# A change to a kernel

A Trainium2 kernel in raw Bass. Each change is traced through the code before it is run; then its result is given, and at the end why.

## The inputs

From the reference program:

~~~python
kernel_name = 'mk_sandwich_d1_jaxref_r4_3a0c24'
~~~

The reference program's inputs, by name, type and shape:

~~~text
L0_attn_x: float32 [16, 1024, 256]
L0_attn_Wq: float32 [256, 256]
L0_attn_Wk: float32 [256, 256]
L0_attn_Wv: float32 [256, 256]
L0_attn_Wo: float32 [256, 256]
L0_attn_lambda_q1: float32 [8]
L0_attn_lambda_k1: float32 [8]
L0_attn_lambda_q2: float32 [8]
L0_attn_lambda_k2: float32 [8]
L0_attn_subln_g: float32 [16]
L0_ffn_gate_w: float32 [32, 256]
L0_ffn_gate_b: float32 [32]
L0_ffn_w1: float32 [32, 257, 1024]
L0_ffn_w2: float32 [32, 1025, 256]
~~~

## The kernel

This version passes the check below. Parts that the changes do not touch are left out, as marked.

~~~python
import math
from contextlib import ExitStack
import numpy as np
import concourse.bass as bass
from concourse import mybir
F32 = mybir.dt.float32
BF16 = mybir.dt.bfloat16
ALU = mybir.AluOpType
ACT = mybir.ActivationFunctionType
AX = mybir.AxisListType
P = 128
S, D = 1024, 256
HEADS, HD = 16, 8
QKH = 2 * HEADS
VD = 2 * HD
EXPERTS, HIDDEN, TOPK = 32, 1024, 8
TILES = S // P
KC = D // P
HALF = S // 2
PARTS = 3
# ... lines 21 to 25 left out
EPS = 1e-5
THETA = 0.0001
SWAP = [i ^ 1 for i in range(32)]
def stack_loads(queue, q_scr, k_scr, first_head, q_stack, k_stack, loaded):
    heads_q = q_scr[bass.ds(first_head, QUAD)].rearrange("(pair c) r d s -> c (r d) pair s", c=2)
    heads_k = k_scr[bass.ds(first_head, QUAD)].rearrange("(pair c) r d s -> c (r d) pair s", c=2)
    for c in range(2):
        row = STACK * c
        for parts in (3, 2, 1):
            rows = parts * HD
            queue.dma_start(q_stack[row:row + rows, :, :], heads_q[c, 0:rows]).then_inc(loaded, 16)
            row += rows
        row = STACK * c
        for part, copies in enumerate((3, 2, 1)):
            for _ in range(copies):
                queue.dma_start(k_stack[row:row + HD, :, c, :],
                                heads_k[c, part * HD:(part + 1) * HD]).then_inc(loaded, 16)
                row += HD
STACK_DMAS = 2 * (3 + 6)
def clear_stacks(engine, q_stack, k_stack, v, attn_t, zeros, cleared):
    engine.memset(k_stack[:], 0.0).then_inc(cleared, 1)
    engine.memset(v[:, :, :, VD * TILES:], 1.0).then_inc(cleared, 1)
    engine.memset(attn_t[:], 0.0).then_inc(cleared, 1)
    engine.memset(zeros[:], 0.0).then_inc(cleared, 1)
    engine.wait_ge(cleared, 4)
    shifts = slice(PRODUCTS, PRODUCTS + 2 * PARTS)
    engine.memset(k_stack[PRODUCTS:PRODUCTS + PARTS, :, :, 0, :], 1.0).then_inc(cleared, 1)
    engine.memset(k_stack[shifts, :, :, 1, :], 1.0).then_inc(cleared, 1)
    engine.wait_ge(cleared, 6)
    engine.memset(k_stack[PRODUCTS:PRODUCTS + PARTS, :, :, 1, :], 0.0).then_inc(cleared, 1)
    engine.wait_ge(cleared, CLEARED)
CLEARED = 7
class Build:
    def __init__(self, nc, io, batches):
        self.nc, self.io, self.B = nc, io, batches
        def scratch(name, shape, dtype):
            return nc.dram_tensor(name, shape, dtype).ap()
        b = batches
        self.q_scr = scratch("q_parts", (b * QKH, PARTS, HD, S), BF16)
        self.k_scr = scratch("k_parts", (b * QKH, PARTS, HD, S), BF16)
        self.v_scr = scratch("v_tiles", (b * HEADS, P, VD * TILES), F32)
        self.max_scr = scratch("max_parts", (b * QKH // QUAD, PARTS, QUAD, S), BF16)
        self.attn_scr = scratch("attention", (b * D, S), F32)
        self.x1_scr = scratch("x1", (b * S, D), F32)
        self.pick_scr = scratch("picked", (b * EXPERTS, S), F32)
# ... lines 71 to 76 stand in the diff
            def sem(name):
                return ctx.enter_context(nc.semaphore("pr_" + name))
# ... lines 79 to 124 stand in the diff
                            x_loaded[u], 16)
                    for ch in range(CHUNKS):
                        scr = self.q_scr if ch < KC else self.k_scr
                        heads = P // HD
# ... lines 129 to 295 stand in the diff
        BUFS = 4
        AHEAD = 2
        GROUPS = 2 * TILES
        LAG = 2
        HEAD = 8
        HALVES = 2 * 2 * GROUPS
        SLOTS = 3
        E_BUFS = 8
        E_GROUPS = E_BUFS // 2
        TRIES = QUAD * TILES
        BLK = 32
        BLOCKS = HALF // BLK
        ROW_DMAS = 3
        loops = quads // BUFS - 1
        with ExitStack() as ctx:
            def sb(name, shape, dt=F32):
                return ctx.enter_context(nc.sbuf_tensor("at_" + name, shape, dt))
            def sem(name):
                return ctx.enter_context(nc.semaphore("at_" + name))
            q_stack, k_stack = sb("q_stack", [P, BUFS, 2, S], BF16), sb("k_stack", [P, BUFS, 2, 2, S], BF16)
            v = sb("v", [P, BUFS, 2, 2 * VD * TILES])
            e = sb("e", [P, E_BUFS, S])
            largest, largest_t = sb("largest", [P, 2, TRIES]), sb("largest_t", [P, BLK])
            zeros, negated, rest = sb("zeros", [P, BLK]), sb("negated", [P, BLK]), sb("rest", [P, BLK])
            parts = sb("parts", [P, PARTS, BLK], BF16)
# ... lines 321 to 325 left out
            sixteen_eps, minus_half = sb("sixteen_eps", [P, BLOCKS]), sb("minus_half", [P, BLOCKS])
            out = sb("out", [P, 2, HALF])
            lam_in, lam_prod = sb("lam_in", [P, 4, HD]), sb("lam_prod", [P, 2, HD])
            lam_dot, lam_exp, neg_lam = sb("lam_dot", [P, 2]), sb("lam_exp", [P, 2]), sb("neg_lam", [P, 1])
            ps_e = ctx.enter_context(nc.psum_tensor("at_ps_e", [P, SLOTS, HALF], F32))
            ps_m = ctx.enter_context(nc.psum_tensor("at_ps_m", [P, 2, S], F32))
            ps_o = ctx.enter_context(nc.psum_tensor("at_ps_o", [P, HALF], F32))
            cleared, lam_loaded, lam_dots, lam_exps = sem("cleared"), sem("lam_loaded"), sem("lam_dots"), sem("lam_exps")
            lam_done, lam_step, pool_set = sem("lam_done"), sem("lam_step"), sem("pool_set")
            stacks_loaded = [sem(f"stacks_loaded{u}") for u in range(BUFS)]
            rows_loaded = [sem(f"rows_loaded{u}") for u in range(BUFS)]
# ... lines 337 to 340 left out
            max_stored, inverse_done, attn_done, out_done = (sem("max_stored"), sem("inverse_done"), sem("attn_done"),
                                                             sem("out_done"))
            out_stored, pool_step = [sem("out_stored0"), sem("out_stored1")], sem("pool_step")
            SPLIT_STEPS, FINISH_STEPS = 4, 10
            block = ctx.enter_context(nc.Block())
            @block.sync
            def _(sp):
# ... lines 348 to 365 left out
                def store(n, u):
                    sp.wait_ge(out_done, n + 1)
                    for g in range(QUAD):
                        rows = self.attn_scr[bass.ds(2 * VD * n + VD * (g // 2), VD)]
                        sp.dma_start(rows[:, (g % 2) * HALF:(g % 2 + 1) * HALF],
                                     out[32 * g:32 * g + VD, u % 2]).then_inc(out_stored[u % 2], 16)
# ... lines 372 to 390 left out
            def _(pool):
# ... lines 392 to 395 left out
                def split(n, base):
                    pool.wait_ge(max_turned, n + 1)
                    nc.gpsimd.tensor_tensor(negated[:], zeros[:], largest_t[:], ALU.subtract).then_inc(pool_step, 1)
                    if not (isinstance(n, int) and n == 0):
                        pool.wait_ge(max_stored, 16 * (P // BLK) * n)
                    nc.gpsimd.tensor_tensor(parts[:, 0], zeros[:], largest_t[:], ALU.subtract).then_inc(pool_step, 1)
                    pool.wait_ge(pool_step, base + 2)
                    nc.gpsimd.tensor_tensor(rest[:], negated[:], parts[:, 0], ALU.subtract).then_inc(pool_step, 1)
                    pool.wait_ge(pool_step, base + 3)
                    nc.gpsimd.tensor_tensor(parts[:, 1], rest[:], zeros[:], ALU.add).then_inc(pool_step, 1)
                    pool.wait_ge(pool_step, base + 4)
                    nc.gpsimd.tensor_tensor(parts[:, 2], rest[:], parts[:, 1], ALU.subtract).then_inc(split_done, 1)
# ... lines 408 to 600 left out
        nc, io, B = self.nc, self.io, self.B
# ... lines 602 to 605 left out
        turns = B // TURN
        BANKS = TILES // 2
        SIDE = TILES // 2
# ... lines 609 to 611 left out
            def sb(name, shape, dt=F32):
                return ctx.enter_context(nc.sbuf_tensor("ro_" + name, shape, dt))
            def sem(name):
                return ctx.enter_context(nc.semaphore("ro_" + name))
            ident = sb("ident", [P, P])
            wo_in, wo = sb("wo_in", [P, KC, D]), sb("wo", [P, KC, D])
            gain, gate_w, gate_b = sb("gain", [P, 1]), sb("gate_w", [P, KC, EXPERTS]), sb("gate_b", [ROWS, 1])
            eps, minus_half, zeros = sb("eps", [P, TILES]), sb("minus_half", [P, TILES]), sb("zeros", [P, TILES])
            attn = sb("attn", [P, 2, KC, S])
            x_in = sb("x_in", [P, 2, TILES, D])
            y_stats, y_mv = sb("y_stats", [P, TILES, 6]), sb("y_mv", [P, TILES, 2])
            y_var, y_rstd = sb("y_var", [P, TILES]), sb("y_rstd", [P, TILES])
# ... lines 624 to 627 left out
            xn = sb("xn", [P, TURN, TILES, D])
            xn_t = sb("xn_t", [P, PAIR, KC, S])
# ... lines 630 to 638 left out
            const_loaded, pool_set, wo_done = sem("const_loaded"), sem("pool_set"), sem("wo_done")
            attn_loaded, x_loaded = [sem("attn_loaded0"), sem("attn_loaded1")], [sem("x_loaded0"), sem("x_loaded1")]
            y_done, y_var_done, y_rstd_done = sem("y_done"), sem("y_var_done"), sem("y_rstd_done")
            z_done, x1_done, x_var_done, x_rstd_done = sem("z_done"), sem("x1_done"), sem("x_var_done"), sem("x_rstd_done")
# ... lines 643 to 648 left out
            passed, pe_passed = sem("passed"), sem("pe_passed")
# ... lines 650 to 922 left out
    def experts(self):
        nc, io, B = self.nc, self.io, self.B
# ... lines 925 to 927 left out
        with ExitStack() as ctx:
            def sb(name, shape, dt=F32):
                return ctx.enter_context(nc.sbuf_tensor("ex_" + name, shape, dt))
            def sem(name):
                return ctx.enter_context(nc.semaphore("ex_" + name))
            ident, one_hot = sb("ident", [P, P]), sb("one_hot", [EXPERTS, EXPERTS, 32])
# ... lines 934 to 939 left out
            ps_t = ctx.enter_context(nc.psum_tensor("ex_ps_t", [P, JC, P], F32))
            ps_o = ctx.enter_context(nc.psum_tensor("ex_ps_o", [P, HALF], F32))
            const_loaded = sem("const_loaded")
            w1_loaded, w2_loaded = [sem("w1_loaded0"), sem("w1_loaded1")], [sem("w2_loaded0"), sem("w2_loaded1")]
            staged, h_done, gelu_done, t_done, t_copied = (sem("staged"), sem("h_done"), sem("gelu_done"), sem("t_done"),
                                                           sem("t_copied"))
            o_done, o_copied, stored = sem("o_done"), sem("o_copied"), [sem("stored0"), sem("stored1")]
# ... lines 947 to 991 left out
            def _(dve):
                dve.sem_inc(o_copied, 1)
                with dve.Fori(0, quads // 2) as i:
                    for u in range(2):
                        q = 2 * i + u
                        dve.wait_ge(t_done, q + 1 + 1)
                        dve.wait_ge(o_done, q + 2)
                        nc.vector.tensor_copy(hidden_t[:], ps_t[:]).then_inc(t_copied, 1)
                        dve.wait_ge(o_done, q + 1 + 2)
                        dve.wait_ge(stored[u], 64 * i + 64)
                        nc.vector.tensor_copy(out[:, u], ps_o[:, 0:D]).then_inc(o_copied, 1)
            @block.tensor
            def _(pe):
                pe.sem_inc(h_done, 2)
                pe.sem_inc(o_done, 2)
                pe.sem_inc(t_done, 1)
                pe.wait_ge(const_loaded, 64)
                with pe.Fori(0, quads // 2) as i:
                    for u in range(2):
# ... lines 1011 to 1013 left out
                        for half in range(2):
                            cols = slice(half * HALF, (half + 1) * HALF)
                            for k in range(KC + 1):
                                for j in range(4):
                                    out_j = ps_h[32 * j:32 * j + 32, cols]
                                    if k < KC:
                                        last = nc.tensor.matmul(out_j, tokens[:, u, k, j], w1[:, u, j, k, cols],
                                                                start=(k == 0), stop=False, tile_position=(0, 32 * j))
                                    else:
                                        last = nc.tensor.matmul(out_j, own[:, u, j], b1[:, cols], start=False, stop=True,
                                                                tile_position=(0, 32 * j))
                        last.then_inc(h_done, 1)
                        pe.wait_ge(gelu_done, q + 1)
                        for k in range(JC):
                            last = nc.tensor.transpose(ps_t[:, k], hidden[:, k * P:(k + 1) * P], ident[:])
                        last.then_inc(t_done, 1)
                        pe.wait_ge(t_copied, q + 1)
                        pe.wait_ge(w2_loaded[u], 64 * (i + 1))
                        pe.wait_ge(o_copied, q + 1)
                        for k in range(JC + 1):
                            for j in range(4):
                                out_j = ps_o[32 * j:32 * j + 32, 0:D]
                                if k < JC:
                                    last = nc.tensor.matmul(out_j, hidden_t[:, k, 32 * j:32 * j + 32], w2[:, u, j, k],
                                                            start=(k == 0), stop=False, tile_position=(0, 32 * j))
                                else:
                                    last = nc.tensor.matmul(out_j, own[:, u, j], b2[:], start=False, stop=True,
                                                            tile_position=(0, 32 * j))
# ... lines 1042 to 1134 stand in the diff
    b.project()
    b.attend()
    with nc.sbuf_tensor("merged_t", [P, KC, EXPERTS, 32], F32) as merged_t:
        b.merged_t = merged_t
        b.route()
        b.experts()
    b.scatter()
def constants():
    pos = np.arange(S, dtype=np.float32)[:, None]
    freq = np.float32(1.0) / np.float32(THETA) ** (np.float32(2.0) * np.arange(HD // 2, dtype=np.float32) / np.float32(HD))
    angle = (pos * freq).astype(np.float64)
    cos = np.repeat(np.cos(angle).T, 2, axis=0)
    sin = np.repeat(np.sin(angle).T, 2, axis=0)
    sin[0::2] *= -1.0
    return {
        "ident": np.eye(P, dtype=np.float32),
        "cos": np.tile(cos, (P // HD, 1)).astype(np.float32),
        "sin": np.tile(sin, (P // HD, 1)).astype(np.float32),
        "one_hot": np.repeat(np.eye(EXPERTS, dtype=np.float32)[:, :, None], 32, axis=2),
# ... lines 1154 to 1158 left out
def kernel(**inputs):
# ... lines 1160 to 1165 left out
    io = {name: nc.dram_tensor(f"in_{name}", a.shape, mybir.dt.from_np(a.dtype), kind="ExternalInput").ap()
          for name, a in arrays.items()}
    batches = arrays["x"].shape[0]
    io["out"] = nc.dram_tensor("out", (batches, S, D), F32, kind="ExternalOutput").ap()
# ... lines 1170 to 1172 left out
~~~

## The check

Each version is built for the chip and then run in the instruction-level simulator with its race detector on. The run must end, and the outputs must be finite and agree with the reference within bounds. A version can fail by a data race, a semaphore race, a deadlock, NaN or inf, wrong values, a read of memory that it has not written, or a refusal by the build. The simulator fills memory that was never written with NaN and refuses most reads of bytes that still belong to an earlier tile.

## Change 1, to the kernel above

~~~diff
--- before.py
+++ after.py
@@ -71,6 +71,9 @@
         self.o_scr = scratch("expert_out", (b * EXPERTS, D), F32)
     def project(self):
         nc, io, B = self.nc, self.io, self.B
+        CHUNKS = 2 * KC
+        RING = CHUNKS
+        pairs = B // 2
         with ExitStack() as ctx:
             def sb(name, shape, dt=F32):
                 return ctx.enter_context(nc.sbuf_tensor("pr_" + name, shape, dt))
@@ -79,46 +82,56 @@
             ident = sb("ident", [P, P])
             cos, sin = sb("cos", [P, S]), sb("sin", [P, S])
             w = sb("w", [P, KC, 3, D])
-            eps = sb("eps", [P, 1])
+            eps, minus_half, zeros = sb("eps", [P, TILES]), sb("minus_half", [P, TILES]), sb("zeros", [P, TILES])
             x_in = sb("x_in", [P, 2, TILES, D])
             stats, mean_var = sb("stats", [P, TILES, 6]), sb("mean_var", [P, TILES, 2])
-            std, rstd = sb("std", [P, TILES]), sb("rstd", [P, TILES])
+            var, rstd = sb("var", [P, TILES]), sb("rstd", [P, TILES])
+            shift, bias = sb("shift", [P, TILES]), sb("bias", [P, TILES])
             xn = sb("xn", [P, TILES, D])
             xn_t = sb("xn_t", [P, 2, KC, S])
             swapped, by_cos, by_sin = sb("swapped", [P, 2, S]), sb("by_cos", [P, 2, S]), sb("by_sin", [P, 2, S])
             rotated, rest = sb("rotated", [P, 2, S]), sb("rest", [P, 2, S])
-            parts = sb("parts", [P, 2, PARTS, S], BF16)
+            parts = sb("parts", [P, RING, PARTS, S], BF16)
             v_out = sb("v_out", [P, 2, HEADS * VD * TILES])
             ps_t = ctx.enter_context(nc.psum_tensor("pr_ps_t", [P, 2, HALF], F32))
             ps_q = ctx.enter_context(nc.psum_tensor("pr_ps_q", [P, 2, S], F32))
             ps_v = ctx.enter_context(nc.psum_tensor("pr_ps_v", [P, 2, 2 * D], F32))
-            const_loaded, eps_set = sem("const_loaded"), sem("eps_set")
+            const_loaded, pool_set = sem("const_loaded"), sem("pool_set")
             x_loaded = [sem("x_loaded0"), sem("x_loaded1")]
-            var_ready, std_ready, xn_ready = sem("var_ready"), sem("std_ready"), sem("xn_ready")
+            var_done, rstd_done, xn_ready = sem("var_done"), sem("rstd_done"), sem("xn_ready")
             t_done, t_copied = sem("t_done"), sem("t_copied")
             q_done, q_read = sem("q_done"), sem("q_read")
             v_done, v_copied = sem("v_done"), sem("v_copied")
-            swap_done, sin_done, rest_done, part3_done = (sem("swap_done"), sem("sin_done"), sem("rest_done"),
-                                                          sem("part3_done"))
-            parts_stored = [sem("parts_stored0"), sem("parts_stored1")]
+            swap_done, sin_done, add_done, rest_done = sem("swap_done"), sem("sin_done"), sem("add_done"), sem("rest_done")
+            part1_done, part2_done, part3_done = sem("part1_done"), sem("part2_done"), sem("part3_done")
+            parts_stored = [sem(f"parts_stored{j}") for j in range(RING)]
             v_stored = [sem("v_stored0"), sem("v_stored1")]
-            dve_step = sem("dve_step")
+            dve_step, pool_step, passed = sem("dve_step"), sem("pool_step"), sem("passed")
             x = io["x"].rearrange("b (t p) d -> b p t d", p=P)
-            CHUNKS = 2 * KC
             CONSTS = 6
-            passed = sem("passed")
             block = ctx.enter_context(nc.Block())
+            def batches(eng, slot, drain):
+                def pair(i, first, last):
+                    for u in range(2):
+                        for ch in range(CHUNKS):
+                            slot(2 * i + u, i, u, ch, lambda lag: not first or CHUNKS * u + ch >= lag, not last or u == 0)
+                pair(0, True, pairs == 1)
+                if pairs > 2:
+                    with eng.Fori(1, pairs - 1) as i:
+                        pair(i, False, False)
+                if pairs > 1:
+                    pair(pairs - 1, False, True)
+                drain()
             @block.sync
             def _(sp):
+                sp.dma_start(x_in[:, 0], x[0]).then_inc(x_loaded[0], 16)
                 sp.dma_start(ident[:], io["ident"]).then_inc(const_loaded, 16)
-                sp.dma_start(x_in[:, 0], x[0]).then_inc(x_loaded[0], 16)
                 for j, name in enumerate(("Wq", "Wk", "Wv")):
                     sp.dma_start(w[:, :, j, :], io[name].rearrange("(k p) n -> p k n", p=P)).then_inc(const_loaded, 16)
                 sp.dma_start(cos[:], io["cos"]).then_inc(const_loaded, 16)
                 sp.dma_start(sin[:], io["sin"]).then_inc(const_loaded, 16)
                 sp.dma_start(x_in[:, 1], x[1]).then_inc(x_loaded[1], 16)
-                def batch(i, u, more):
-                    n = 2 * i + u
+                def batch(n, u, more):
                     if more:
                         sp.wait_ge(xn_ready, n + 1)
                         sp.dma_start(x_in[:, u], x[bass.ds(n + 2, 1)].rearrange("o p t d -> (o p) t d")).then_inc(
@@ -129,167 +142,204 @@
                         sp.wait_ge(part3_done, CHUNKS * n + ch + 1 + 2)
                         dst = scr[bass.ds(n * QKH + (ch % KC) * heads, heads)]
                         for r in range(PARTS):
-                            sp.dma_start(dst[:, r], parts[:, ch % 2, r, :]).then_inc(parts_stored[ch % 2], 16)
-                    sp.wait_ge(v_copied, CHUNKS * n + TILES // 2 + 2)
+                            sp.dma_start(dst[:, r], parts[:, ch, r, :]).then_inc(parts_stored[ch], 16)
+                    sp.wait_ge(v_copied, CHUNKS * (n + 1) + 2)
                     sp.dma_start(self.v_scr[bass.ds(n * HEADS, HEADS)].rearrange("h p m -> p h m"),
                                  v_out[:, u].rearrange("p (h m) -> p h m", h=HEADS)).then_inc(v_stored[u], 16)
-                if B > 2:
-                    with sp.Fori(0, B // 2 - 1) as i:
+                if pairs > 1:
+                    with sp.Fori(0, pairs - 1) as i:
                         for u in range(2):
-                            batch(i, u, True)
+                            batch(2 * i + u, u, True)
                 for u in range(2):
-                    batch(B // 2 - 1, u, False)
+                    batch(B - 2 + u, u, False)
+                for j in range(RING):
+                    sp.wait_ge(parts_stored[j], 16 * PARTS * (B + 1))
                 for u in range(2):
-                    sp.wait_ge(parts_stored[u], 16 + 16 * PARTS * 2 * B)
-                    sp.wait_ge(v_stored[u], 16 + 16 * (B // 2))
+                    sp.wait_ge(v_stored[u], 16 * (pairs + 1))
             @block.gpsimd
             def _(pool):
-                nc.gpsimd.memset(eps[:], EPS).then_inc(eps_set, 1)
+                nc.gpsimd.memset(eps[:], EPS).then_inc(pool_set, 1)
+                nc.gpsimd.memset(minus_half[:], -0.5).then_inc(pool_set, 1)
+                nc.gpsimd.memset(zeros[:], 0.0).then_inc(pool_set, 1)
+                pool.wait_ge(pool_set, 3)
                 pool.sem_inc(sin_done, 2)
                 pool.sem_inc(part3_done, 2)
+                def scale(m):
+                    pool.wait_ge(var_done, m + 1)
+                    nc.gpsimd.tensor_tensor(var[:], mean_var[:, :, 1], eps[:], ALU.add).then_inc(pool_step, 1)
+                    pool.wait_ge(pool_step, 3 * m + 1)
+                    if not (isinstance(m, int) and m == 0):
+                        pool.wait_ge(xn_ready, m)
+                    nc.gpsimd.tensor_tensor(rstd[:], var[:], minus_half[:], ALU.pow).then_inc(pool_step, 1)
+                    pool.wait_ge(pool_step, 3 * m + 2)
+                    nc.gpsimd.tensor_tensor(shift[:], mean_var[:, :, 0], rstd[:], ALU.mult).then_inc(pool_step, 1)
+                    pool.wait_ge(pool_step, 3 * m + 3)
+                    nc.gpsimd.tensor_tensor(bias[:], zeros[:], shift[:], ALU.subtract).then_inc(rstd_done, 1)
+                def third_part(c, ch):
+                    pool.wait_ge(part2_done, c + 1)
+                    nc.gpsimd.tensor_tensor(parts[:, ch, 2], rest[:, ch % 2], parts[:, ch, 1], ALU.subtract).then_inc(
+                        part3_done, 1)
+                def slot(n, i, u, ch, has, more):
+                    c = CHUNKS * n + ch
+                    if ch == 1 and more:
+                        scale(n + 1)
+                    pool.wait_ge(swap_done, c + 1)
+                    pool.wait_ge(add_done, c - 1 + 2)
+                    nc.gpsimd.tensor_tensor(by_sin[:, ch % 2], swapped[:, ch % 2], sin[:], ALU.mult).then_inc(sin_done, 1)
+                    if has(3):
+                        third_part(c - 3, (ch - 3) % RING)
+                def drain():
+                    for c in range(CHUNKS * B - 3, CHUNKS * B):
+                        third_part(c, c % RING)
+                scale(0)
                 pool.wait_ge(const_loaded, 16 * CONSTS)
-                def times_sin(n, ch):
-                    c = CHUNKS * n + ch
-                    pool.wait_ge(swap_done, c + 1)
-                    pool.wait_ge(rest_done, c - 1 + 2)
-                    nc.gpsimd.tensor_tensor(by_sin[:, ch % 2], swapped[:, ch % 2], sin[:], ALU.mult).then_inc(sin_done, 1)
-                def third_part(n, ch):
-                    c = CHUNKS * n + ch
-                    pool.wait_ge(rest_done, c + 1 + 2)
-                    nc.gpsimd.tensor_tensor(parts[:, ch % 2, 2], rest[:, ch % 2], parts[:, ch % 2, 1],
-                                            ALU.subtract).then_inc(part3_done, 1)
-                with pool.Fori(0, B) as n:
-                    for ch in range(0, CHUNKS, 2):
-                        for j in range(2):
-                            times_sin(n, ch + j)
-                        for j in range(2):
-                            third_part(n, ch + j)
+                batches(pool, slot, drain)
             @block.scalar
             def _(act):
-                act.wait_ge(eps_set, 1)
                 act.sem_inc(t_copied, 2)
                 act.sem_inc(v_copied, 2)
                 for u in range(2):
                     act.sem_inc(v_stored[u], 16)
-                with act.Fori(0, B // 2) as i:
-                    for u in range(2):
-                        n = 2 * i + u
-                        act.wait_ge(var_ready, n + 1)
-                        nc.scalar.activation(std[:], mean_var[:, :, 1], ACT.Sqrt, bias=eps[:]).then_inc(std_ready, 1)
-                        act.wait_ge(v_done, 4 * (n - 1) + 8)
-                        for j in range(4):
-                            act.wait_ge(t_done, 4 * n + j + 1 + 1)
-                            nc.scalar.copy(xn_t[:, u, j % KC, (j // KC) * HALF:(j // KC + 1) * HALF],
-                                           ps_t[:, j % 2]).then_inc(t_copied, 1)
+                for j in range(RING):
+                    act.sem_inc(parts_stored[j], 16 * PARTS)
+                def normalise(m, u):
+                    act.wait_ge(rstd_done, m + 1)
+                    if not (isinstance(m, int) and m == 0):
+                        act.wait_ge(t_done, TILES // 2 * m)
+                    for t in range(TILES):
+                        last = nc.scalar.activation(xn[:, t], x_in[:, u, t], ACT.Identity, bias=bias[:, t:t + 1],
+                                                    scale=rstd[:, t:t + 1])
+                    last.then_inc(xn_ready, 1)
+                def copy_transposed(m, u, j):
+                    if j == 0:
+                        act.wait_ge(v_done, CHUNKS * (m - 1) + 8)
+                    act.wait_ge(t_done, 4 * m + j + 1)
+                    nc.scalar.copy(xn_t[:, u, j % KC, (j // KC) * HALF:(j // KC + 1) * HALF], ps_t[:, j % 2]).then_inc(
+                        t_copied, 1)
+                def first_part(c, n, ch):
+                    act.wait_ge(add_done, c + 1 + 2)
+                    act.wait_ge(parts_stored[ch], 16 * PARTS * (n + 1))
+                    nc.scalar.copy(parts[:, ch, 0], rotated[:, ch % 2]).then_inc(part1_done, 1)
+                def second_part(c, ch):
+                    act.wait_ge(rest_done, c + 1 + 2)
+                    nc.scalar.copy(parts[:, ch, 1], rest[:, ch % 2]).then_inc(part2_done, 1)
+                def slot(n, i, u, ch, has, more):
+                    c = CHUNKS * n + ch
+                    if has(1):
+                        first_part(c - 1, n if ch else n - 1, (ch - 1) % RING)
+                    if has(2):
+                        second_part(c - 2, (ch - 2) % RING)
+                    if ch == 2 and more:
+                        for j in range(2):
+                            copy_transposed(n + 1, 1 - u, j)
+                    if ch == 0:
                         act.wait_ge(v_stored[u], 16 * i + 16)
-                        v_view = v_out[:, u].rearrange("p (m k) -> p k m", k=TILES)
-                        for pr in range(TILES // 2):
-                            act.wait_ge(v_done, 4 * n + pr + 1 + 8)
-                            nc.scalar.copy(v_view[:, 2 * pr:2 * pr + 2, :],
-                                           ps_v[:, pr % 2].rearrange("p (k m) -> p k m", k=2)).then_inc(v_copied, 1)
+                    act.wait_ge(v_done, CHUNKS * n + ch + 1 + 8)
+                    v_view = v_out[:, u].rearrange("p (m k) -> p k m", k=TILES)
+                    nc.scalar.copy(v_view[:, 2 * ch:2 * ch + 2, :],
+                                   ps_v[:, ch % 2].rearrange("p (k m) -> p k m", k=2)).then_inc(v_copied, 1)
+                    if ch == 1 and more:
+                        normalise(n + 1, 1 - u)
+                    if ch == 2 and more:
+                        for j in range(2, 4):
+                            copy_transposed(n + 1, 1 - u, j)
+                def drain():
+                    c = CHUNKS * B
+                    first_part(c - 1, B - 1, (c - 1) % RING)
+                    second_part(c - 2, (c - 2) % RING)
+                    second_part(c - 1, (c - 1) % RING)
+                normalise(0, 0)
+                for j in range(4):
+                    copy_transposed(0, 0, j)
+                batches(act, slot, drain)
             @block.vector
             def _(dve):
                 dve.sem_inc(q_read, 2)
+                dve.sem_inc(add_done, 2)
                 dve.sem_inc(rest_done, 2)
-                for u in range(2):
-                    dve.sem_inc(parts_stored[u], 16)
-                dve.wait_ge(const_loaded, 16 * CONSTS)
-                def norm(i, u, steps):
-                    n = 2 * i + u
+                def statistics(m, i, u):
                     dve.wait_ge(x_loaded[u], 16 * (i + 1))
                     for t in range(TILES):
                         last = nc.vector.bn_stats(stats[:, t], x_in[:, u, t])
                     last.then_inc(dve_step, 1)
-                    dve.wait_ge(dve_step, steps + 1)
+                    dve.wait_ge(dve_step, m + 1)
+                    if not (isinstance(m, int) and m == 0):
+                        dve.wait_ge(rstd_done, m)
                     dve.sem_inc(passed, 1)
                     for t in range(TILES):
                         last = nc.vector.bn_aggr(mean_var[:, t], stats[:, t])
-                    last.then_inc(var_ready, 1)
-                    dve.wait_ge(std_ready, n + 1)
-                    nc.vector.reciprocal(rstd[:], std[:]).then_inc(dve_step, 1)
-                    dve.wait_ge(dve_step, steps + 2)
-                    dve.wait_ge(t_done, 4 * n + 1)
-                    for t in range(TILES):
-                        last = nc.vector.tensor_scalar(xn[:, t], x_in[:, u, t], mean_var[:, t, 0:1], rstd[:, t:t + 1],
-                                                       ALU.subtract, ALU.mult)
-                    last.then_inc(xn_ready, 1)
-                def swap(n, ch):
+                    last.then_inc(var_done, 1)
+                def add(c, ch):
+                    dve.wait_ge(sin_done, c + 1 + 2)
+                    dve.wait_ge(q_read, c + 1 + 2)
+                    dve.wait_ge(rest_done, c - 1 + 2)
+                    nc.vector.tensor_tensor(rotated[:, ch % 2], by_cos[:, ch % 2], by_sin[:, ch % 2], ALU.add).then_inc(
+                        add_done, 1)
+                def leave_out(c, ch):
+                    dve.wait_ge(part1_done, c + 1)
+                    dve.wait_ge(part3_done, c - 1 + 2)
+                    nc.vector.tensor_tensor(rest[:, ch % 2], rotated[:, ch % 2], parts[:, ch, 0], ALU.subtract).then_inc(
+                        rest_done, 1)
+                def slot(n, i, u, ch, has, more):
                     c = CHUNKS * n + ch
                     dve.wait_ge(q_done, c + 1)
                     dve.wait_ge(sin_done, c - 1 + 2)
                     dve.sem_inc(passed, 1)
                     nc.vector.stream_shuffle(swapped[:, ch % 2], ps_q[:, ch % 2], mask=SWAP).then_inc(swap_done, 1)
+                    dve.wait_ge(add_done, c - 1 + 2)
                     nc.vector.tensor_tensor(by_cos[:, ch % 2], ps_q[:, ch % 2], cos[:], ALU.mult).then_inc(q_read, 1)
-                def split(n, ch, k, steps):
-                    b, c = ch % 2, CHUNKS * n + ch
-                    dve.wait_ge(sin_done, c + 1 + 2)
-                    dve.wait_ge(q_read, c + 1 + 2)
-                    dve.wait_ge(part3_done, c - 1 + 2)
-                    nc.vector.tensor_tensor(rotated[:, b], by_cos[:, b], by_sin[:, b], ALU.add).then_inc(dve_step, 1)
-                    dve.wait_ge(dve_step, steps + 1)
-                    dve.wait_ge(parts_stored[b], 16 * PARTS * k + 16)
-                    nc.vector.tensor_copy(parts[:, b, 0], rotated[:, b]).then_inc(dve_step, 1)
-                    dve.wait_ge(dve_step, steps + 2)
-                    nc.vector.tensor_tensor(rest[:, b], rotated[:, b], parts[:, b, 0], ALU.subtract).then_inc(
-                        dve_step, 1)
-                    dve.wait_ge(dve_step, steps + 3)
-                    nc.vector.tensor_copy(parts[:, b, 1], rest[:, b]).then_inc(rest_done, 1)
-                NORM_STEPS, SPLIT_STEPS = 2, 3
-                STEPS = NORM_STEPS + CHUNKS * SPLIT_STEPS
-                def batch(i, u, more):
-                    n = 2 * i + u
-                    base = NORM_STEPS + n * STEPS
-                    for ch in range(0, CHUNKS, 2):
-                        for j in range(2):
-                            swap(n, ch + j)
-                        for j in range(2):
-                            split(n, ch + j, 2 * n + ch // 2, base)
-                            base = base + SPLIT_STEPS
-                        if ch == 0 and more:
-                            norm(i + u, 1 - u, base)
-                            base = base + NORM_STEPS
-                norm(0, 0, 0)
-                if B > 2:
-                    with dve.Fori(0, B // 2 - 1) as i:
-                        for u in range(2):
-                            batch(i, u, True)
-                batch(B // 2 - 1, 0, True)
-                batch(B // 2 - 1, 1, False)
+                    if has(1):
+                        add(c - 1, (ch - 1) % RING)
+                    if has(2):
+                        leave_out(c - 2, (ch - 2) % RING)
+                    if ch == 0 and more:
+                        statistics(n + 1, i + u, 1 - u)
+                def drain():
+                    c = CHUNKS * B
+                    add(c - 1, (c - 1) % RING)
+                    leave_out(c - 2, (c - 2) % RING)
+                    leave_out(c - 1, (c - 1) % RING)
+                statistics(0, 0, 0)
+                dve.wait_ge(const_loaded, 16 * CONSTS)
+                batches(dve, slot, drain)
             @block.tensor
             def _(pe):
-                pe.sem_inc(t_done, 1)
                 pe.sem_inc(v_done, 8)
                 pe.wait_ge(const_loaded, 16 * CONSTS)
-                with pe.Fori(0, B // 2) as i:
-                    for u in range(2):
-                        n = 2 * i + u
-                        pe.wait_ge(xn_ready, n + 1)
-                        for j in range(4):
-                            pe.wait_ge(t_copied, 4 * n + j - 1 + 2)
-                            for t in range(4):
-                                last = nc.tensor.transpose(ps_t[:, j % 2, t * P:(t + 1) * P],
-                                                           xn[:, 4 * (j // KC) + t, (j % KC) * P:(j % KC + 1) * P],
-                                                           ident[:])
-                            last.then_inc(t_done, 1)
-                        pe.wait_ge(t_copied, 4 * n + 4 + 2)
-                        for ch in range(CHUNKS):
-                            pe.wait_ge(q_read, CHUNKS * n + ch - 1 + 2)
-                            cols = slice((ch % KC) * P, (ch % KC + 1) * P)
-                            for half in range(2):
-                                for k in range(KC):
-                                    last = nc.tensor.matmul(
-                                        ps_q[:, ch % 2, half * HALF:(half + 1) * HALF], w[:, k, ch // KC, cols],
-                                        xn_t[:, u, k, half * HALF:(half + 1) * HALF], start=(k == 0), stop=(k == KC - 1))
-                            last.then_inc(q_done, 1)
-                        for pr in range(TILES // 2):
-                            pe.wait_ge(v_copied, 4 * n + pr - 1 + 2)
-                            for j in range(2):
-                                t = 2 * pr + j
-                                for k in range(KC):
-                                    last = nc.tensor.matmul(
-                                        ps_v[:, pr % 2, j * D:(j + 1) * D], xn_t[:, u, k, t * P:(t + 1) * P],
-                                        w[:, k, 2, :], start=(k == 0), stop=(k == KC - 1))
-                            last.then_inc(v_done, 1)
+                def transposes(m, banks):
+                    pe.wait_ge(xn_ready, m + 1)
+                    for j in banks:
+                        pe.wait_ge(t_copied, 4 * m + j - 1 + 2)
+                        for t in range(4):
+                            last = nc.tensor.transpose(ps_t[:, j % 2, t * P:(t + 1) * P],
+                                                       xn[:, 4 * (j // KC) + t, (j % KC) * P:(j % KC + 1) * P], ident[:])
+                        last.then_inc(t_done, 1)
+                def slot(n, i, u, ch, has, more):
+                    c = CHUNKS * n + ch
+                    if ch == 0:
+                        pe.wait_ge(t_copied, 4 * (n + 1) + 2)
+                    pe.wait_ge(q_read, c - 1 + 2)
+                    cols = slice((ch % KC) * P, (ch % KC + 1) * P)
+                    for half in range(2):
+                        for k in range(KC):
+                            last = nc.tensor.matmul(
+                                ps_q[:, ch % 2, half * HALF:(half + 1) * HALF], w[:, k, ch // KC, cols],
+                                xn_t[:, u, k, half * HALF:(half + 1) * HALF], start=(k == 0), stop=(k == KC - 1))
+                    last.then_inc(q_done, 1)
+                    if ch == 2 and more:
+                        transposes(n + 1, (0, 1))
+                    pe.wait_ge(v_copied, c - 1 + 2)
+                    for j in range(2):
+                        t = 2 * ch + j
+                        for k in range(KC):
+                            last = nc.tensor.matmul(
+                                ps_v[:, ch % 2, j * D:(j + 1) * D], xn_t[:, u, k, t * P:(t + 1) * P], w[:, k, 2, :],
+                                start=(k == 0), stop=(k == KC - 1))
+                    last.then_inc(v_done, 1)
+                    if ch == 2 and more:
+                        transposes(n + 1, (2, 3))
+                transposes(0, range(4))
+                batches(pe, slot, lambda: None)
     def attend(self):
         nc, io, B = self.nc, self.io, self.B
         quads = B * QKH // QUAD
@@ -1042,93 +1092,131 @@
                         last.then_inc(o_done, 1)
     def scatter(self):
         nc, io, B = self.nc, self.io, self.B
+        BUFS = 4
+        SIDE = TILES // 2
         with ExitStack() as ctx:
             def sb(name, shape, dt=F32):
                 return ctx.enter_context(nc.sbuf_tensor("sc_" + name, shape, dt))
             def sem(name):
                 return ctx.enter_context(nc.semaphore("sc_" + name))
-            eps = sb("eps", [P, 1])
-            picked, expert_out = sb("picked", [EXPERTS, 2, S]), sb("expert_out", [EXPERTS, 2, D])
-            x1 = sb("x1", [P, 2, TILES, D])
+            eps, minus_half, zeros = sb("eps", [P, TILES]), sb("minus_half", [P, TILES]), sb("zeros", [P, TILES])
+            picked, expert_out = sb("picked", [P, BUFS, S]), sb("expert_out", [P, BUFS, D])
+            x1 = sb("x1", [P, BUFS, TILES, D])
             stats, mean_var = sb("stats", [P, TILES, 6]), sb("mean_var", [P, TILES, 2])
-            std, rstd = sb("std", [P, TILES]), sb("rstd", [P, TILES])
-            z, out = sb("z", [P, 2, TILES, D]), sb("out", [P, 2, TILES, D])
+            var, rstd = sb("var", [P, TILES]), sb("rstd", [P, TILES])
+            shift, bias = sb("shift", [P, TILES]), sb("bias", [P, TILES])
+            out = sb("out", [P, BUFS, TILES, D])
             ps = ctx.enter_context(nc.psum_tensor("sc_ps", [P, 2, TILES, D], F32))
-            eps_set = sem("eps_set")
-            loaded = [sem("loaded0"), sem("loaded1")]
-            y_done, y_var, y_std, z_done, out_done = (sem("y_done"), sem("y_var"), sem("y_std"), sem("z_done"),
-                                                      sem("out_done"))
-            stored, dve_step = [sem("stored0"), sem("stored1")], sem("dve_step")
+            pool_set, cleared = sem("pool_set"), sem("cleared")
+            loaded = [sem(f"loaded{u}") for u in range(BUFS)]
+            y_done, var_done, rstd_done, z_done, out_done = (sem("y_done"), sem("var_done"), sem("rstd_done"),
+                                                             sem("z_done"), sem("out_done"))
+            stored = [sem(f"stored{u}") for u in range(BUFS)]
+            dve_step, pool_step, passed = sem("dve_step"), sem("pool_step"), sem("passed")
             dst = io["out"].rearrange("b (t p) d -> b p t d", p=P)
-            passed = sem("passed")
+            turns = B // BUFS
             block = ctx.enter_context(nc.Block())
             @block.sync
             def _(sp):
-                with sp.Fori(0, B // 2) as i:
-                    for u in range(2):
-                        n = 2 * i + u
-                        sp.wait_ge(out_done, n - 1 + 2)
-                        sp.dma_start(picked[:, u], self.pick_scr[bass.ds(n * EXPERTS, EXPERTS)]).then_inc(loaded[u], 16)
-                        sp.dma_start(expert_out[:, u], self.o_scr[bass.ds(n * EXPERTS, EXPERTS)]).then_inc(loaded[u], 16)
-                        sp.dma_start(x1[:, u], self.x1_scr[bass.ds(n * S, S)].rearrange("(t p) d -> p t d", p=P)).then_inc(
-                            loaded[u], 16)
+                def load(n, u):
+                    sp.dma_start(picked[0:EXPERTS, u], self.pick_scr[bass.ds(n * EXPERTS, EXPERTS)]).then_inc(loaded[u], 16)
+                    sp.dma_start(expert_out[0:EXPERTS, u], self.o_scr[bass.ds(n * EXPERTS, EXPERTS)]).then_inc(loaded[u], 16)
+                    sp.dma_start(x1[:, u], self.x1_scr[bass.ds(n * S, S)].rearrange("(t p) d -> p t d", p=P)).then_inc(
+                        loaded[u], 16)
+                def store(n, u):
+                    sp.wait_ge(out_done, 2 * (n + 1))
+                    sp.dma_start(dst[bass.ds(n, 1)].rearrange("o p t d -> (o p) t d"), out[:, u]).then_inc(stored[u], 16)
+                sp.wait_ge(cleared, 2)
+                for u in range(BUFS):
+                    load(u, u)
+                if turns > 1:
+                    with sp.Fori(0, turns - 1) as i:
+                        for u in range(BUFS):
+                            store(BUFS * i + u, u)
+                            load(BUFS * (i + 1) + u, u)
+                for u in range(BUFS):
+                    store(B - BUFS + u, u)
+                for u in range(BUFS):
+                    sp.wait_ge(stored[u], 16 * (turns + 1))
             @block.gpsimd
             def _(pool):
-                nc.gpsimd.memset(eps[:], EPS).then_inc(eps_set, 1)
-                pool.sem_inc(out_done, 2)
-                with pool.Fori(0, B // 2) as i:
-                    for u in range(2):
-                        n = 2 * i + u
-                        pool.wait_ge(z_done, n + 1 + 2)
-                        pool.wait_ge(stored[u], 16 * i + 16)
-                        nc.gpsimd.tensor_tensor(out[:, u].rearrange("p t d -> p (t d)"), z[:, u].rearrange("p t d -> p (t d)"),
-                                                x1[:, u].rearrange("p t d -> p (t d)"), ALU.add).then_inc(out_done, 1)
+                nc.gpsimd.memset(expert_out[:], 0.0).then_inc(cleared, 1)
+                nc.gpsimd.memset(eps[:], EPS).then_inc(pool_set, 1)
+                nc.gpsimd.memset(minus_half[:], -0.5).then_inc(pool_set, 1)
+                nc.gpsimd.memset(zeros[:], 0.0).then_inc(pool_set, 1)
+                pool.wait_ge(pool_set, 3)
+                def scale(n):
+                    pool.wait_ge(var_done, n + 1)
+                    nc.gpsimd.tensor_tensor(var[:], mean_var[:, :, 1], eps[:], ALU.add).then_inc(pool_step, 1)
+                    pool.wait_ge(pool_step, 3 * n + 1)
+                    nc.gpsimd.tensor_tensor(rstd[:], var[:], minus_half[:], ALU.pow).then_inc(pool_step, 1)
+                    pool.wait_ge(pool_step, 3 * n + 2)
+                    nc.gpsimd.tensor_tensor(shift[:], mean_var[:, :, 0], rstd[:], ALU.mult).then_inc(pool_step, 1)
+                    pool.wait_ge(pool_step, 3 * n + 3)
+                    nc.gpsimd.tensor_tensor(bias[:], zeros[:], shift[:], ALU.subtract).then_inc(rstd_done, 1)
+                with pool.Fori(0, turns) as i:
+                    for u in range(BUFS):
+                        n = BUFS * i + u
+                        scale(n)
+                        pool.wait_ge(z_done, 2 * n + 1 + 4)
+                        nc.gpsimd.tensor_tensor(out[:, u, 0:SIDE], out[:, u, 0:SIDE], x1[:, u, 0:SIDE], ALU.add).then_inc(
+                            out_done, 1)
             @block.scalar
             def _(act):
-                act.wait_ge(eps_set, 1)
-                for u in range(2):
+                act.sem_inc(z_done, 4)
+                for u in range(BUFS):
                     act.sem_inc(stored[u], 16)
-                with act.Fori(0, B // 2) as i:
-                    for u in range(2):
-                        n = 2 * i + u
-                        act.wait_ge(y_var, n + 1)
-                        nc.scalar.activation(std[:], mean_var[:, :, 1], ACT.Sqrt, bias=eps[:]).then_inc(y_std, 1)
-                        act.wait_ge(out_done, n + 1 + 2)
-                        act.dma_start(dst[bass.ds(n, 1)].rearrange("o p t d -> (o p) t d"), out[:, u]).then_inc(stored[u], 16)
-                for u in range(2):
-                    act.wait_ge(stored[u], 16 * (B // 2) + 16)
+                with act.Fori(0, turns) as i:
+                    for u in range(BUFS):
+                        n = BUFS * i + u
+                        act.wait_ge(rstd_done, n + 1)
+                        act.wait_ge(stored[u], 16 * i + 16)
+                        for side in range(2):
+                            for t in range(side * SIDE, (side + 1) * SIDE):
+                                last = nc.scalar.activation(out[:, u, t], ps[:, u % 2, t], ACT.Identity,
+                                                            bias=bias[:, t:t + 1], scale=rstd[:, t:t + 1])
+                            last.then_inc(z_done, 1)
             @block.vector
             def _(dve):
-                dve.sem_inc(z_done, 2)
-                with dve.Fori(0, B // 2) as i:
-                    for u in range(2):
-                        n = 2 * i + u
-                        for t in range(TILES):
-                            dve.wait_ge(y_done, TILES * n + t + 2 - t % 2)
-                            last = nc.vector.bn_stats(stats[:, t], ps[:, u, t])
-                        last.then_inc(dve_step, 1)
-                        dve.wait_ge(dve_step, 2 * n + 1)
-                        dve.sem_inc(passed, 1)
-                        for t in range(TILES):
-                            last = nc.vector.bn_aggr(mean_var[:, t], stats[:, t])
-                        last.then_inc(y_var, 1)
-                        dve.wait_ge(y_std, n + 1)
-                        nc.vector.reciprocal(rstd[:], std[:]).then_inc(dve_step, 1)
-                        dve.wait_ge(dve_step, 2 * n + 2)
-                        dve.wait_ge(out_done, n - 1 + 2)
-                        for t in range(TILES):
-                            last = nc.vector.tensor_scalar(z[:, u, t], ps[:, u, t], mean_var[:, t, 0:1], rstd[:, t:t + 1],
-                                                           ALU.subtract, ALU.mult)
-                        last.then_inc(z_done, 1)
+                nc.vector.memset(picked[:], 0.0).then_inc(cleared, 1)
+                def statistics(n, u):
+                    if not (isinstance(n, int) and n == 0):
+                        dve.wait_ge(var_done, n)
+                    for t in range(TILES):
+                        dve.wait_ge(y_done, TILES * n + t + 2 - t % 2)
+                        last = nc.vector.bn_stats(stats[:, t], ps[:, u % 2, t])
+                    last.then_inc(dve_step, 1)
+                    dve.wait_ge(dve_step, n + 1)
+                    if not (isinstance(n, int) and n == 0):
+                        dve.wait_ge(z_done, 2 * n + 4)
+                    dve.sem_inc(passed, 1)
+                    for t in range(TILES):
+                        last = nc.vector.bn_aggr(mean_var[:, t], stats[:, t])
+                    last.then_inc(var_done, 1)
+                def residual(n, u):
+                    dve.wait_ge(z_done, 2 * n + 2 + 4)
+                    nc.vector.tensor_tensor(out[:, u, SIDE:], out[:, u, SIDE:], x1[:, u, SIDE:], ALU.add).then_inc(out_done, 1)
+                statistics(0, 0)
+                if turns > 1:
+                    with dve.Fori(0, turns - 1) as i:
+                        for u in range(BUFS):
+                            n = BUFS * i + u
+                            statistics(n + 1, u + 1)
+                            residual(n, u)
+                for u in range(BUFS):
+                    n = B - BUFS + u
+                    if u + 1 < BUFS:
+                        statistics(n + 1, u + 1)
+                    residual(n, u)
             @block.tensor
             def _(pe):
-                with pe.Fori(0, B // 2) as i:
-                    for u in range(2):
-                        n = 2 * i + u
+                with pe.Fori(0, turns) as i:
+                    for u in range(BUFS):
+                        n = BUFS * i + u
                         pe.wait_ge(loaded[u], 48 * (i + 1))
-                        pe.wait_ge(z_done, n - 1 + 2)
+                        pe.wait_ge(z_done, 2 * (n - 1) + 4)
                         for t in range(TILES):
-                            nc.tensor.matmul(ps[:, u, t], picked[:, u, t * P:(t + 1) * P], expert_out[:, u],
+                            nc.tensor.matmul(ps[:, u % 2, t], picked[:, u, t * P:(t + 1) * P], expert_out[:, u],
                                              start=True, stop=True).then_inc(y_done, 1)
 def build(nc, io, batches):
     b = Build(nc, io, batches)
~~~

### Trace

1. The hunks in order.
   - project setup: moves `CHUNKS` up; adds `RING`, `pairs`; widens `eps`; adds `minus_half`, `zeros`, `var`, `shift`, `bias`; gives `parts` four slots with `parts_stored[j]`; adds `add_done`, `part1_done`, `part2_done`, `rstd_done`, `pool_step`.
   - project engines: one `slot` per chunk on four engines, with lags of 1, 2 and 3. Normalisation moves to ScalarE as an Identity activation and rstd to GpSimd by `ALU.pow`. Sync stores from `parts[:, ch]`.
   - scatter: four buffers. `picked` and `expert_out` grow to P rows and are cleared by two engines. ScalarE writes `out`; GpSimd and VectorE each add half of `x1` and each increment `out_done`. Sync does loads and stores.

2. Space. The project tensors come to about 138,200 bytes per partition (`parts` 24,576, `x_in` 16,384, `xn_t` 16,384, `v_out` 16,384 and the rest). The Trainium skill's SBUF page gives about 208 KiB usable. Scatter needs about 86 KB. In project, PSUM holds 2 + 4 + 2 banks; in scatter `ps` is 16 KiB, exactly eight banks. All of it fits.

3. Project, rotation chain. Can a two-slot buffer be overwritten early? PE chunk c waits `q_read >= c+1` over an initial 2, so reads 0..c-2 are finished. `swapped` waits `sin_done >= c+1`, `by_cos` and `by_sin` wait `add_done >= c+1`, `rotated` waits `rest_done >= c+1`, and `rest` waits `part3_done >= c+1`. Each means use c-2 is over. For c=0 the value is 1, covered by the initial 2; for c=5 it is 6, so items 0..3. ScalarE's read of `rotated` ends before `leave_out` through `part1_done`, and its read of `rest` ends before `third_part` through `part2_done`.

4. Project, `parts` ring. `first_part` waits `parts_stored[ch] >= 48*(n+1)`. Batch 0 needs the initial 48. Batch 1 needs 96, which is all three stores of batch 0, so no partial count meets it. Planes 1 and 2 follow plane 0 through `part1_done`, `rest_done`, `part2_done`. The final wait of `48*(B+1)` matches.

5. Project, normalisation. Does `statistics(m)` rewrite `stats` under the previous `bn_aggr`? It runs at ch=0 of batch m-1, after `q_done` of that chunk, which needs xn of m-1, hence `rstd_done`, hence `var_done`. `mean_var` is guarded by `rstd_done >= m`; `rstd` and `bias` by `xn_ready >= m`; `xn` by `t_done >= 4m`; `xn_t` by `v_done >= 4(m-1)+8`, which is batches up to m-2. Reloading `x_in[:, u]` waits `xn_ready`, which follows both readers.

6. Does project stall? For batch 0: stats of batch 1 at VectorE ch 0, `scale(1)` at GpSimd ch 1, `normalise(1)` at ScalarE after the ch 1 V copy, transposes banks 0 and 1 at PE ch 2, copies on ScalarE ch 2. V chunk 2 then needs `v_copied >= 3`, that is, chunk 0 copied. Each need points to an earlier slot or to an item already issued. The lags agree: `leave_out(s-2)` in VectorE slot s needs `first_part(s-2)` from ScalarE slot s-1 and `third_part(s-4)` from GpSimd slot s-1. In `drain`, each engine has its outstanding one, two or three items. No cycle appears.

7. Scatter, first readers. `picked[:]` and `expert_out[:]` are zeroed before the loads, and Sync waits `cleared >= 2`. Two engines increment it, yet the total is only 2, so both are needed. PE reads all 128 rows after `loaded[u] >= 48*(i+1)`, which follows the clears. Rows 32..127 are zero, so the product is unchanged.

8. Scatter, PSUM and statistics. PE batch n waits `z_done >= 2(n-1)+4`, so batches up to n-2 have been read out of slot `u % 2`. `bn_stats` waits for both tiles of a bank (`t + 2 - t % 2`). `stats` waits `var_done >= n`; `mean_var` and, through it, `rstd` and `bias` wait `z_done >= 2n+4`. At u=3, `u+1 = 4` indexes only `ps[:, 0]`. These places hold.

9. Scatter, `out_done`. Sync runs `sp.wait_ge(out_done, 2 * (n + 1))`. GpSimd increments after its half; VectorE increments after `out[:, u, SIDE:]`. Does value 2(n+1) always mean one of each for every batch up to n? VectorE's order is `statistics(n + 1, u + 1)`, then `residual(n, u)`.
   - n=0: `statistics(0)`, `statistics(1)`, then `residual(0)`.
   - GpSimd's add for batch 0 needs `z_done >= 5` and gives `out_done` = 1.
   - GpSimd's `scale(1)` needs `var_done >= 2`, posted by `bn_aggr` inside `statistics(1)`, ahead of `residual(0)`.
   - ScalarE batch 1 needs `rstd_done >= 2` and `stored[1] >= 16`, the latter from its own initial increment. Its first half gives `z_done` = 7.
   - GpSimd's add for batch 1 needs `z_done >= 2*1+1+4 = 7`. It gives `out_done` = 2.
   Nothing along that path waits for `residual(0)`. So `store(0)`'s wait for 2 can be met either by GpSimd 0 plus VectorE 0, or by GpSimd 0 plus GpSimd 1.

10. Does another wait close it? A search for a GpSimd or ScalarE wait on VectorE's residual finds none: `scale` waits `var_done` and its own steps, the add waits `z_done`, and `out_done` is waited on by Sync alone. The lead is bounded at one batch, since `var_done >= 3` comes after `residual(0)` in the VectorE queue, which the Trainium skill's PSUM page calls strict FIFO. One batch suffices. Batch 6 shows the same: GpSimd 0..7 gives 8, VectorE 0..5 gives 6, total 14 = 2*7, and `residual(6)` may be unfinished.

11. What depends on it: the store reads `out[:, u, SIDE:]` and the following `load(BUFS*(i+1)+u, u)` overwrites `x1[:, u]`, both used by that residual. In likely timing one VectorE add beats four small GpSimd operations, four activations and a GpSimd add, so the data may well come out right. The ambiguity of the wait does not depend on timing, since the two increments are unordered on every schedule.

12. Weighing: the project rewrite closes at every place checked, and scatter's buffers are otherwise guarded. The one fault is a semaphore raised by two engines whose increments are not ordered against an intermediate wait. A data race on `out` is the consequence, but the wait itself is the first complaint, so a semaphore race is forecast. The remaining doubt is whether the checker reports it when GpSimd never gets ahead in the simulated run.

Verdict before the run: it fails with a semaphore race (chance of passing: 14 in 100).

### Result

The version failed with a semaphore race.

~~~text
SemaphoreRace: Pool (I-11028) increments semaphore 215:sc_out_done from 2 to 3 and is not ordered after SP (I-11804)'s wait for it >= 2, which can be met by DVE (I-11234) (incremented it to 2) and also by this update: on hardware the wait may pass after either.
~~~

## Trying a fix

Step 9 found this fault: Pool I-11028 raises `sc_out_done` from 2 to 3, unordered against SP I-11804's wait for 2, which DVE I-11234 met. The two adds need separate counts; chaining the engines would only tie their halves together. No other printed count has this slip.

~~~diff
--- before.py
+++ after.py
@@ -1112,4 +1112,5 @@
             y_done, var_done, rstd_done, z_done, out_done = (sem("y_done"), sem("var_done"), sem("rstd_done"),
                                                              sem("z_done"), sem("out_done"))
+            residual_done = sem("residual_done")
             stored = [sem(f"stored{u}") for u in range(BUFS)]
             dve_step, pool_step, passed = sem("dve_step"), sem("pool_step"), sem("passed")
@@ -1125,5 +1126,6 @@
                         loaded[u], 16)
                 def store(n, u):
-                    sp.wait_ge(out_done, 2 * (n + 1))
+                    sp.wait_ge(out_done, n + 1)
+                    sp.wait_ge(residual_done, n + 1)
                     sp.dma_start(dst[bass.ds(n, 1)].rearrange("o p t d -> (o p) t d"), out[:, u]).then_inc(stored[u], 16)
                 sp.wait_ge(cleared, 2)
@@ -1196,5 +1198,6 @@
                 def residual(n, u):
                     dve.wait_ge(z_done, 2 * n + 2 + 4)
-                    nc.vector.tensor_tensor(out[:, u, SIDE:], out[:, u, SIDE:], x1[:, u, SIDE:], ALU.add).then_inc(out_done, 1)
+                    nc.vector.tensor_tensor(out[:, u, SIDE:], out[:, u, SIDE:], x1[:, u, SIDE:], ALU.add).then_inc(
+                        residual_done, 1)
                 statistics(0, 0)
                 if turns > 1:
~~~

GpSimd alone now raises `out_done` and VectorE alone raises `residual_done`, once per batch, so the two waits for n + 1 prove both halves of batch n and of all earlier ones. The patch takes one more semaphore and adds no wait on a compute engine, so a cycle is unlikely. What remains is a fault hidden behind this one late in scatter, or values out of bounds from the new normalisation. Chance of passing: 89 in 100.

The patched version passed the check.

The run confirms that separate counts end the semaphore race and that the rest of the change passes the check; it was not run on a chip. The patch cures the fault: GpSimd's add for batch 1 can no longer stand in for `residual(0, 0)`. It gives up no overlap, only one more semaphore. Issuing `residual(n, u)` before `statistics(n + 1, u + 1)` would also order the increments, but gives up statistics running ahead. That order was not run, and the project and scatter parts of the change were never tested apart.

## Why change 1 failed

The rule comes from how a wait for at least a count works: an increment it did not count, but that could stand in for one it counted, is safe only when it is ordered after the wait, or after the increments the wait counted. GpSimd's add for batch 1 is ordered after neither, because `statistics(1, 1)` stands before `residual(0, 0)`. Before the change GpSimd alone raised `out_done`, once per batch.

On a chip the early wait would let the store read `out[:, u, SIDE:]` before the residual, and the next `load` overwrite `x1[:, u]`. The code allows this harm; the Trainium skill says engines synchronise only through semaphores. Whether timing would show it is not run.

The trace in hindsight. Step 9 decided it: "either by GpSimd 0 plus VectorE 0, or by GpSimd 0 plus GpSimd 1", with its count of 7 on `z_done` recounted as right. Step 10 correctly found no wait holding GpSimd behind `residual(0)`, and its batch 6 sum, 8 + 6 = 14, holds.

Step 7's shared `cleared` does reach 2 only with both increments, and the patched version keeps it.

The result settles step 12's doubt: the checker reports the ambiguity even though, in this run, VectorE made the increment to 2 first.

To carry over. When a change splits one producer's work over two engines that raise one semaphore, check for each intermediate wait whether one engine can run a trip ahead and supply the other's increment.
